# A change to a kernel

A Trainium2 kernel in raw Bass. Each change is traced through the code before it is run; then its result is given, and at the end why.

## The inputs

From the reference program:

~~~python
kernel_name = 'mk_gps_d2_gnn_r32_b128f1'
~~~

The reference program's inputs, by name, type and shape:

~~~text
x: float32 [625, 256]
src: int32 [20000]
dst: int32 [20000]
edge_attr_16: float32 [20000, 16]
edge_attr_4: float32 [20000, 4]
edge_type_8: int32 [20000]
L0_gnn_W1: float32 [8, 256, 256]
L0_gnn_self_w1: float32 [256, 256]
L0_gnn_b1: float32 [256]
L0_gnn_W2: float32 [8, 256, 256]
L0_gnn_self_w2: float32 [256, 256]
L0_gnn_b2: float32 [256]
L0_mix_Wqkv: float32 [768, 256]
L0_mix_bqkv: float32 [768]
L0_mix_Wproj: float32 [256, 256]
L0_mix_bproj: float32 [256]
L0_mix_temperature: float32 [1, 8, 1, 1]
L0_ffn_router_w: float32 [32, 256]
L0_ffn_router_b: float32 [32]
L0_ffn_W1: float32 [32, 256, 64]
L0_ffn_b1: float32 [32, 64]
L0_ffn_W2: float32 [32, 64, 256]
L0_ffn_b2: float32 [32, 256]
L1_gnn_W_up0: float32 [64, 64]
L1_gnn_W_up1: float32 [64, 64]
L1_gnn_M1: float32 [16, 64]
L1_gnn_M2: float32 [64, 64]
L1_gnn_M3: float32 [64, 64]
L1_gnn_M4: float32 [64, 256]
L1_gnn_W_lin0: float32 [64, 64]
L1_gnn_W_lin1: float32 [64, 64]
L1_gnn_Wsc0: float32 [64, 64]
L1_gnn_Wsc1: float32 [64, 64]
L1_gnn_Wc0: float32 [64, 5]
L1_gnn_Wc1: float32 [64, 4]
L1_gnn_WB0: float32 [64, 64]
L1_gnn_WB1: float32 [64, 64]
L1_gnn_gamma0: float32 [64]
L1_gnn_beta0: float32 [64]
L1_gnn_gamma1: float32 [64]
L1_mix_W_qkv: float32 [256, 384]
L1_mix_W_out: float32 [128, 256]
L1_mix_b_out: float32 [256]
L1_ffn_ln1_w: float32 [256]
L1_ffn_ln2_w: float32 [256]
L1_ffn_wq: float32 [256, 256]
L1_ffn_wk: float32 [128, 256]
L1_ffn_wv: float32 [128, 256]
L1_ffn_wo: float32 [256, 256]
L1_ffn_router_w: float32 [8, 256]
L1_ffn_w1: float32 [8, 682, 256]
L1_ffn_w2: float32 [8, 256, 682]
L1_ffn_w3: float32 [8, 682, 256]
~~~

## The kernel

This version passes the check below. Parts that the changes do not touch are left out, as marked.

~~~python
from contextlib import ExitStack
import numpy as np
import concourse.bass as bass
from concourse import mybir
F32 = mybir.dt.float32
I32 = mybir.dt.int32
ALU = mybir.AluOpType
ACT = mybir.ActivationFunctionType
AX = mybir.AxisListType
N = 625
P = 125
NT = N // P
D = 256
E = 20000
ET = 160
EP = ET * 128
GROUP = 4
BUFS = 4
GROUPS = ET // GROUP
ITER = BUFS * GROUP
LOOPS = ET // ITER
R = 8
PASSES = 3
CHUNKS = NT + 1
H0, HD0 = 8, 32
E0, HID0 = 32, 64
C = 64
H1, HD1 = 4, 32
NH, NKV, HD = 4, 2, 64
NE = 8
# ... lines 31 to 36 stand in the diff
ROWS = {}
_at = 0
for _name, _n in [("gnn_b1", D), ("gnn_b2", D), ("bqkv", 768), ("bproj", D), ("temp", H0),
                  ("router_b0", E0), ("b_out", D), ("ln1", D), ("ln2", D)]:
    ROWS[_name] = (_at, _n)
    _at += _n
NROWS = _at
class Kernel:
    def __init__(self):
        self.sem, self.buf = {}, {}
        self.dve_n = [0]
class Signal:
    def __init__(self, sem, base):
        self.sem, self.base = sem, base
class Chain:
    def __init__(self, eng, sem, n):
        self.eng, self.sem, self.n = eng, sem, n
    def step(self, instruction):
        instruction.then_inc(self.sem, 1)
        self.n[0] += 1
        self.eng.wait_ge(self.sem, self.n[0])
def nodes(t):
    return slice(t * P, (t + 1) * P)
def load_all(nc, K, A):
    S, B = K.sem, K.buf
    @K.block.sync
    def _(sp):
        sp.dma_start(B["x"][:], A["x"].rearrange("(t p) d -> p t d", p=P)).then_inc(S["x_loaded"], 16)
        sp.dma_start(B["rows"][:], A["rows"].partition_broadcast(P)).then_inc(S["rows_loaded"], 16)
        sp.dma_start(B["eint"][:], A["eint"]).then_inc(S["eint_loaded"], 16)
        sp.dma_start(B["dst_rows"][:], A["dst_rows"]).then_inc(S["eint_loaded"], 16)
# ... lines 68 to 73 left out
        sp.dma_start(B["router0"][:], A["router0"].rearrange("(c p) n -> p c n", p=128)).then_inc(S["ffn0_loaded"], 16)
        sp.dma_start(B["f1b"][:], A["f1b"]).then_inc(S["ffn0_loaded"], 16)
        sp.dma_start(B["f2b"][:], A["f2b"]).then_inc(S["ffn0_loaded"], 16)
        sp.dma_start(B["c64"][:], A["c64"]).then_inc(S["gnn1_loaded"], 16)
        sp.dma_start(B["m4"][0:C, :], A["m4"]).then_inc(S["gnn1_loaded"], 16)
        sp.dma_start(B["m4"][C:2 * C, :], A["m4"]).then_inc(S["gnn1_loaded"], 16)
        sp.dma_start(B["sh"][:], A["sh"]).then_inc(S["gnn1_loaded"], 16)
        sp.dma_start(B["r"][0:32, :], A["rbf"]).then_inc(S["rbf_loaded"], 16)
        sp.dma_start(B["wqkv1"][:], A["wqkv1"].rearrange("(c p) n -> p c n", p=128)).then_inc(S["mix1_loaded"], 16)
        sp.dma_start(B["wout1"][:], A["wout1"]).then_inc(S["mix1_loaded"], 16)
# ... lines 84 to 88 left out
    def _(pool):
        pool.memset(B["ident"][:], 0.0).then_inc(S["pool_chain"], 1)
        pool.memset(B["m123"][:], 0.0).then_inc(S["zeroed"], 1)
# ... lines 92 to 94 left out
        pool.affine_select(out=B["ident"][:], in_=B["ident"][:], compare_op=ALU.not_equal, fill=1.0, base=0,
                           pattern=[[-1, 128]], channel_multiplier=1).then_inc(S["consts"], 1)
        pool.affine_select(out=B["causal"][:, N - P:N], in_=B["causal"][:, N - P:N], compare_op=ALU.is_ge, fill=-1e30,
                           base=0, pattern=[[-1, P]], channel_multiplier=1).then_inc(S["consts"], 1)
        pool.iota(B["iota"][:], pattern=[[1, 2 * P]], base=0, channel_multiplier=0,
                  allow_small_or_imprecise_dtypes=True).then_inc(S["consts"], 1)
        pool.iota(B["count"][:], pattern=[[-1, E0]], base=E0, channel_multiplier=0,
                  allow_small_or_imprecise_dtypes=True).then_inc(S["consts"], 1)
    @K.block.scalar
    def _(act):
        act.wait_ge(S["zeroed"], 1)
        for g in range(2):
            act.dma_start(B["m123"][16 * g:16 * g + 16, 0, C * g:C * g + C], A["m1"]).then_inc(S["m123_loaded"], 16)
            act.dma_start(B["m123"][C * g:C * g + C, 1, C * g:C * g + C], A["m2"]).then_inc(S["m123_loaded"], 16)
            act.dma_start(B["m123"][C * g:C * g + C, 2, C * g:C * g + C], A["m3"]).then_inc(S["m123_loaded"], 16)
def row(K, name):
    at, n = ROWS[name]
    return K.buf["rows"][:, at:at + n]
def edge_indices(nc, K, PS):
    S, B = K.sem, K.buf
# ... lines 115 to 124 left out
    ones = K.tmp("ei_ones", [1, 128])
    stat_ps, first_ps = PS[0], PS[1]
    dve_sem, pe_sem = S["ei_dve"], S["ei_pe"]
    @K.block.vector
    def _(dve):
        ch = Chain(dve, S["dve_chain"], K.dve_n)
        dve.wait_ge(S["eint_loaded"], 32)
        ch.step(nc.vector.tensor_copy(rows_f[:], B["dst_rows"][:]))
# ... lines 133 to 142 left out
        ch.step(nc.vector.tensor_copy(cast[:], B["eint"][:]))
        nc.vector.tensor_copy(B["src_idx"][:], cast[:, 0, :])
        nc.vector.scalar_tensor_tensor(B["rel_idx"][:], cast[:, 1, :], float(N), cast[:, 0, :], ALU.mult, ALU.add)
# ... lines 146 to 151 left out
        nc.vector.tensor_scalar(B["spans"][:, 0, :], line[:, 2, :], flag[:, 0:1], None, ALU.max)
        for p in range(1, PASSES):
            nc.vector.memset(B["spans"][:, p, :], 1)
        nc.vector.tensor_scalar(B["npass"][:], flag[:, 0:1], float(PASSES - 1), 1.0, ALU.mult, ALU.add)
        nc.vector.tensor_scalar(B["chunk_at"][:, 0, :], first[:], float(D), None, ALU.mult)
# ... lines 157 to 160 left out
            nc.vector.tensor_scalar(B["dst_rel"][:, p, :], cast[:, 2, :], -float(2 * P * p), None, ALU.add)
        dve.wait_ge(pe_sem, 2)
        nc.vector.scalar_tensor_tensor(B["dst_rel"][:, 0, :].rearrange("e (g k) -> e g k", k=GROUP),
                                       first_ps[:, 0:GROUPS].unsqueeze(2).to_broadcast([128, GROUPS, GROUP]), -float(P),
                                       cast[:, 2, :].rearrange("e (g k) -> e g k", k=GROUP), ALU.mult, ALU.add)
    @K.block.tensor
    def _(pe):
        pe.wait_ge(S["consts"], 4)
        pe.wait_ge(dve_sem, 1)
        for a in range(3):
            last = nc.tensor.transpose(stat_ps[0:1, GROUPS * a:GROUPS * (a + 1)], stat[:, a:a + 1], B["ident"][0:GROUPS, 0:GROUPS])
        last.then_inc(pe_sem, 1)
        pe.wait_ge(dve_sem, 2)
        nc.tensor.matmul(first_ps[:, 0:GROUPS], ones[:], first[:], start=True, stop=True).then_inc(pe_sem, 1)
def layer_norm(nc, K, PS, tag, x, xn, xnT):
    S, B = K.sem, K.buf
# ... lines 177 to 184 left out
    turned = K.shared("turned", NT)
    @K.block.vector
    def _(dve):
        ch = Chain(dve, S["dve_chain"], K.dve_n)
# ... lines 189 to 200 left out
    def _(act):
        act.wait_ge(var_ready.sem, var_ready.base + 1)
        nc.scalar.activation(std[:], var[:], ACT.Sqrt).then_inc(std_ready.sem, 1)
        for t in range(NT):
            act.wait_ge(turned.sem, turned.base + t + 1)
            nc.scalar.copy(xnT[:, :, nodes(t)], PS[t][:, 0:2 * P].rearrange("p (c n) -> p c n", c=2))
    @K.block.tensor
    def _(pe):
        pe.wait_ge(S["consts"], 4)
        for t in range(NT):
            pe.wait_ge(xn_ready.sem, xn_ready.base + t + 1)
            for c in range(2):
                last = nc.tensor.transpose(PS[t][:, P * c:P * c + P], xn[:, t, 128 * c:128 * c + 128], B["ident"][0:P, 0:P])
            last.then_inc(turned.sem, 1)
def to_feature_major(nc, K, PS, tag, parts, out):
    B = K.buf
    turned = K.shared("turned", NT)
    @K.block.tensor
    def _(pe):
        for t in range(NT):
            for i, part in enumerate(parts(t)):
                last = nc.tensor.transpose(PS[t][:, P * i:P * i + P], part, B["ident"][0:P, 0:P])
            last.then_inc(turned.sem, 1)
    @K.block.scalar
    def _(act):
        for t in range(NT):
            act.wait_ge(turned.sem, turned.base + t + 1)
            k = len(parts(t))
            nc.scalar.copy(out[:, :, nodes(t)], PS[t][:, 0:k * P].rearrange("p (c n) -> p c n", c=k))
def rgcn_tables(nc, K, PS, tag, xT, W, self_w, loaded, table, bias, total):
    B = K.buf
    stage = K.tmp(f"{tag}_stage", [P, NT, R, D])
    made = K.shared("rows_made", (R // 2 + 1) * NT)
    stored = K.shared("rows_stored", 16 * NT)
    self_done = K.shared("self_done", NT)
    copied = [K.shared(f"rows_copied{i}", NT * R // 4) for i in range(2)]
    G = R // 2
# ... lines 238 to 256 left out
    def _(act):
        for n in range(0, NT * G, 2):
            act.wait_ge(made.sem, made.base + n + 1)
            t, g = n // G, n % G
            nc.scalar.copy(stage[:, t, 2 * g:2 * g + 2, :], PS[n % 4][0:P, 0:2 * D].rearrange("p (r d) -> p r d", r=2)).then_inc(copied[0].sem, 1)
    @K.block.vector
    def _(dve):
        for n in range(1, NT * G, 2):
            dve.wait_ge(made.sem, made.base + n + 1)
            t, g = n // G, n % G
            nc.vector.tensor_copy(stage[:, t, 2 * g:2 * g + 2, :], PS[n % 4][0:P, 0:2 * D].rearrange("p (r d) -> p r d", r=2)).then_inc(copied[1].sem, 1)
        for t in range(NT):
            dve.wait_ge(made.sem, made.base + NT * G + t + 1)
            nc.vector.tensor_tensor(total[:, t, :], PS[4 + t % 2][0:P, 0:D], bias, ALU.add).then_inc(self_done.sem, 1)
    @K.block.sync
    def _(sp):
        for t in range(NT):
            for c in range(2):
                sp.wait_ge(copied[c].sem, copied[c].base + (t + 1) * G // 2)
            sp.dma_start(table.rearrange("r n d -> n r d")[nodes(t)], stage[:, t, :, :]).then_inc(stored.sem, 16)
        sp.wait_ge(stored.sem, stored.base + 16 * NT)
# ... lines 278 to 287 left out
def gathers(nc, K, pool, base, table, index, idx, got, free, filled, extra=None):
    S = K.sem
# ... lines 290 to 293 left out
            pool.sem_inc(S["gate"], 1)
            nc.gpsimd.tensor_copy(idx[:, b, :], index[:, bass.ds(i * ITER + b * GROUP, GROUP)]).then_inc(S["idx_copied"], 1)
            pool.wait_ge(S["idx_copied"], (base + n) * BUFS + b + 1)
            pool.sem_inc(S["gate"], 1)
# ... lines 298 to 311 left out
    at, spans = place
# ... lines 313 to 316 left out
        last = nc.tensor.matmul(sums[0:P, bass.ds(at, D)], onehot(k)[:, 0:P], rows(k), start=False, stop=False, skip_group_check=True)
    last.then_inc(done, 1)
def rgcn_edges(nc, K, layer, table, total, relu, out, pieces):
    S, B = K.sem, K.buf
    tag = f"e{layer}"
    got = K.tmp(f"{tag}_got", [128, BUFS, GROUP, D])
# ... lines 323 to 325 left out
    free, filled, hot = ([S[f"{n}{b}"] for b in range(BUFS)] for n in ("free", "filled", "hot"))
    zeroed = K.shared("sums_zeroed", 1)
# ... lines 328 to 330 left out
    def _(pool):
        gathers(nc, K, pool, base_of(pool), table, B["rel_idx"], idx, got, free, filled)
    @K.block.vector
    def _(dve):
        base = base_of(dve)
# ... lines 336 to 340 left out
                    last = nc.vector.tensor_scalar(onehot[:, b, k, :], B["iota"][:], tile_scalar(B["dst_rel"], p, i * ITER + b * GROUP + k),
                                                   None, ALU.is_equal)
# ... lines 343 to 346 left out
        ch = Chain(dve, S["dve_chain"], K.dve_n)
# ... lines 348 to 354 left out
    def _(act):
        for slot in range(LOOPS):
            pieces["act"](slot)
    @K.block.tensor
    def _(pe):
        base = base_of(pe)
# ... lines 361 to 372 left out
    S, B = K.sem, K.buf
# ... lines 374 to 379 left out
    made, evacuated, added, squared, summed, rooted, ready, turned = (
        K.new(f"tq_{n}") for n in ("made", "evacuated", "added", "squared", "summed", "rooted", "ready", "turned"))
# ... lines 382 to 397 left out
                last = nc.tensor.transpose(PS[4 + t % 4][:, P * i:P * i + P], qkv[:, t, 128 * i:128 * i + 128], B["ident"][0:P, 0:P])
# ... lines 399 to 401 left out
        ch = Chain(dve, S["dve_chain"], K.dve_n)
# ... lines 403 to 436 left out
        self.nc, self.K, self.first, self.qkT, self.v1, self.sums = nc, K, first, qkT, v1, sums
        self.w = K.tmp(f"ta{first}_w", [P, 2, NT, N])
        self.score = [K.psum(f"ta{first}_score{i}", [P, 512]) for i in range(2)]
        self.py = K.psum(f"ta{first}_py", [P, 512])
        self.scored, self.weighted = (K.shared(n, TAYLOR * NT * 2) for n in ("scored", "weighted"))
        self.summed, self.taken = (K.shared(n, TAYLOR) for n in ("summed", "taken"))
# ... lines 443 to 445 left out
        nc, pe, K = self.nc, self.nc.tensor, self.K
# ... lines 447 to 470 left out
        nc, act, K = self.nc, self.nc.scalar, self.K
# ... lines 472 to 477 left out
                                     bias=K.buf["taylor_a"][:]).then_inc(self.weighted.sem, 1)
# ... lines 479 to 483 left out
    S, B = K.sem, K.buf
# ... lines 485 to 490 left out
    def _(pe):
        pe.wait_ge(vsum, 1)
        for t in range(NT):
            last = nc.tensor.matmul(PS[0][0:P, 0:H0 * (HD0 + 1)], const[:], v1[:, t, :, :].rearrange("p h d -> p (h d)"), start=(t == 0), stop=(t == NT - 1))
        last.then_inc(vsum, 1)
    @K.block.vector
    def _(dve):
        ch = Chain(dve, S["dve_chain"], K.dve_n)
# ... lines 499 to 509 left out
    S = K.sem
    made = K.shared("projected", NT)
    @K.block.tensor
    def _(pe):
        pe.wait_ge(loaded[0], loaded[1])
        for t in range(NT):
            k = W.shape[1]
            for c in range(k):
                last = nc.tensor.matmul(PS[t][0:P, 0:D], yT[:, c, nodes(t)], W[:, c, :], start=(c == 0), stop=(c == k - 1))
            last.then_inc(made.sem, 1)
    @K.block.vector
    def _(dve):
        ch = Chain(dve, S["dve_chain"], K.dve_n)
# ... lines 523 to 528 left out
def first_of(nc, ch, value, masked, score, best, count, width, out):
    ch.step(nc.vector.tensor_reduce(best[:], value[:], AX.X, ALU.max))
    ch.step(nc.vector.tensor_tensor(masked[:], value[:], best[:].unsqueeze(2).to_broadcast([P, NT, width]), ALU.is_equal))
    ch.step(nc.vector.tensor_tensor(score[:], masked[:], count[:, 0:width].unsqueeze(1).to_broadcast([P, NT, width]), ALU.mult))
    ch.step(nc.vector.tensor_reduce(best[:], score[:], AX.X, ALU.max))
    ch.step(nc.vector.tensor_tensor(out[:], score[:], best[:].unsqueeze(2).to_broadcast([P, NT, width]), ALU.is_equal))
def routed_ffn(nc, K, PS, x, xT, hidT, f2):
    S, B = K.sem, K.buf
    KC = E0 * HID0 // 128
    logits = K.tmp("rf_logits", [P, NT, E0])
    masked = K.tmp("rf_masked", [P, NT, E0])
    score = K.tmp("rf_score", [P, NT, E0])
    hot = K.tmp("rf_hot", [P, NT, E0])
    best = K.tmp("rf_best", [P, NT])
# ... lines 543 to 545 left out
    routed, chosen, turned, copied, made, rectified, masked_out, summed, taken, selected = (
        K.new(f"rf_{n}") for n in ("routed", "chosen", "turned", "copied", "made", "rectified", "masked_out", "summed", "taken", "selected"))
    halves = HALVES
# ... lines 549 to 553 left out
        nc.gpsimd.affine_select(out=sel[:], in_=sel[:], compare_op=ALU.is_ge, fill=0.0, base=0,
                                pattern=[[1, E0 * HID0]], channel_multiplier=-HID0).then_inc(selected, 1)
        pool.wait_ge(selected, 2)
        nc.gpsimd.affine_select(out=sel[:], in_=sel[:], compare_op=ALU.is_ge, fill=0.0, base=HID0 - 1,
                                pattern=[[-1, E0 * HID0]], channel_multiplier=HID0).then_inc(selected, 1)
# ... lines 559 to 563 left out
                last = nc.tensor.matmul(PS[0][0:P, E0 * t:E0 * t + E0], xT[:, c, nodes(t)], B["router0"][:, c, :], start=(c == 0), stop=(c == 1))
# ... lines 565 to 567 left out
            last = nc.tensor.transpose(PS[1][0:E0, P * t:P * t + P], hot[:, t, :], B["ident"][0:P, 0:P])
# ... lines 569 to 589 left out
    def _(act):
        for k in range(KC):
            for i, (lo, hi) in enumerate(halves):
                n = 2 * k + i
                act.wait_ge(made, n + 1)
                nc.scalar.activation(hidT[:, k, lo:hi], PS[n % 3][:, 0:hi - lo], ACT.Relu, bias=B["f1b"][:, k:k + 1]).then_inc(rectified, 1)
# ... lines 596 to 636 left out
    def _(act):
        for t in range(NT):
            act.wait_ge(turned, t + 1)
            nc.scalar.copy(hT[:, :, nodes(t)], PS[t][0:C, 0:4 * P].rearrange("p (c n) -> p c n", c=4)).then_inc(copied, 1)
    @K.block.vector
    def _(dve):
        for t in range(NT):
            dve.wait_ge(made, t + 1)
            nc.vector.tensor_copy(stage[:, t, :, :], PS[t][0:P, 0:D].rearrange("p (x c) -> p x c", x=4)).then_inc(staged, 1)
    @K.block.sync
    def _(sp):
        sp.wait_ge(staged, NT)
        sp.dma_start(table.rearrange("(t p) d -> p t d", p=P), stage[:].rearrange("p t x c -> p t (x c)")).then_inc(stored, 16)
        sp.wait_ge(stored, 16)
# ... lines 651 to 677 left out
def equivariant_edges(nc, K, table, r, msg_nodes):
    S, B = K.sem, K.buf
    G = GROUP
# ... lines 681 to 696 left out
    STEPS = 7
# ... lines 698 to 707 left out
    def _(pool):
        gathers(nc, K, pool, start(pool), table, B["src_idx"], idx, got, free, filled)
# ... lines 710 to 915 left out
def linear_attention(nc, K, PS, xT, outT):
    S, B = K.sem, K.buf
    F = H1 * HD1
# ... lines 919 to 987 left out
def rms_norm(nc, K, PS, tag, x, weight, out, outT):
# ... lines 989 to 995 left out
    ready = K.shared("normalised", NT)
    turned = K.shared("turned", NT)
# ... lines 998 to 1008 left out
    def _(act):
        act.wait_ge(ms_ready.sem, ms_ready.base + 1)
        nc.scalar.activation(std[:], ms[:], ACT.Sqrt).then_inc(std_ready.sem, 1)
        for t in range(NT):
            act.wait_ge(turned.sem, turned.base + t + 1)
            nc.scalar.copy(outT[:, :, nodes(t)], PS[t][:, 0:2 * P].rearrange("p (c n) -> p c n", c=2))
    @K.block.tensor
    def _(pe):
        for t in range(NT):
            pe.wait_ge(ready.sem, ready.base + t + 1)
            for c in range(2):
                last = nc.tensor.transpose(PS[t][:, P * c:P * c + P], out[:, t, 128 * c:128 * c + 128], B["ident"][0:P, 0:P])
            last.then_inc(turned.sem, 1)
def attention_qkv(nc, K, PS, xT, qT, kT, v):
# ... lines 1023 to 1026 left out
    made, taken, v_taken, ready, turned, turned_out = (K.new(f"aq_{n}") for n in ("made", "taken", "v_taken", "ready", "turned", "turned_out"))
# ... lines 1028 to 1068 left out
def causal_attention(nc, K, qT, kT, v, y):
# ... lines 1070 to 1078 left out
    scored, masked, topped, exped, turned, copied, summed, normed = (
# ... lines 1080 to 1082 left out
    def _(pe):
        def score(n):
            h, t = units[n]
            at, width = HD * (h // 2), (t + 1) * P
            if n >= 2:
                pe.wait_ge(masked, n - 1)
            for lo in range(0, width, 512):
                hi = min(lo + 512, width)
                last = nc.tensor.matmul(ps[n % 2][:, lo:hi], qT[at:at + HD, h % 2, nodes(t)], kT[at:at + HD, lo:hi], start=True, stop=True, tile_position=(at, 0))
            last.then_inc(scored, 1)
        def value(n):
            h, t = units[n]
            pe.wait_ge(exped, n + 1)
            if n >= 2:
                pe.wait_ge(copied, n - 1)
            for s in range(t + 1):
                bank, at = (pt[n % 2], P * s) if s < 4 else (pt4, 256 * (n % 2))
                last = nc.tensor.transpose(bank[:, at:at + P], probs[:, n % 2, nodes(s)], B["ident"][0:P, 0:P])
            last.then_inc(turned, 1)
# ... lines 1102 to 1106 left out
            last.then_inc(summed, 1)
# ... lines 1108 to 1113 left out
    def _(dve):
        ch = Chain(dve, S["dve_chain"], K.dve_n)
        def finish(n):
            h, t = units[n]
            dve.wait_ge(exped, n + 1)
            ch.step(nc.vector.reciprocal(top[:, n, 3:4], top[:, n, 2:3]))
            dve.wait_ge(summed, n + 1)
            nc.vector.tensor_scalar(y[:, t, HD * h:HD * h + HD], py[:, 0:HD], top[:, n, 3:4], None, ALU.mult).then_inc(normed, 1)
        for n, (h, t) in enumerate(units):
            width = (t + 1) * P
            dve.wait_ge(scored, n + 1)
            if n >= 2:
                dve.wait_ge(exped, n - 1)
            nc.vector.scalar_tensor_tensor(scores[:, n % 2, 0:width], ps[n % 2][:, 0:width], float(HD) ** -0.5, B["causal"][:, N - width:N], ALU.mult, ALU.add).then_inc(masked, 1)
            dve.wait_ge(masked, n + 1)
# ... lines 1129 to 1134 left out
    def _(act):
        for n, (h, t) in enumerate(units):
            width = (t + 1) * P
            act.wait_ge(topped, n + 1)
            if n >= 2:
                act.wait_ge(turned, n - 1)
            nc.scalar.activation(probs[:, n % 2, 0:width], scores[:, n % 2, 0:width], ACT.Exp, bias=top[:, n, 1:2], accum_out=top[:, n, 2:3]).then_inc(exped, 1)
            act.wait_ge(turned, n + 1)
            if n >= 2:
                act.wait_ge(summed, n - 1)
            k = min(t + 1, 4)
            first = nc.scalar.copy(probsT[:, n % 2, 0:k, :].rearrange("p s n -> p (s n)"), pt[n % 2][:, 0:k * P])
# ... lines 1147 to 1247 stand in the diff
        nc.scalar.activation(logits[:], logits[:], ACT.Exp).then_inc(exped, 1)
    @K.block.vector
    def _(dve):
# ... lines 1251 to 1256 stand in the diff
        nc.vector.tensor_tensor(logits[:], logits[:], wide(best), ALU.subtract).then_inc(ready, 1)
        dve.wait_ge(exped, 1)
# ... lines 1259 to 1280 stand in the diff
            for b in range(BUFS):
                S[f"{n}{b}"] = K.new(f"{n}{b}")
        def shared(name, total):
            if name not in signals:
                signals[name] = [K.new(name), 0]
            sem, base = signals[name]
            signals[name][1] += total
            return Signal(sem, base)
        K.shared = shared
        def keep(name, shape, dt=F32):
            t = whole.enter_context(nc.sbuf_tensor(name, shape, dt))
            B[name] = t
            return t
        def dram(name, shape):
# ... lines 1295 to 1329 stand in the diff
        B["W"] = wide_mem.enter_context(nc.sbuf_tensor("wide_weights", [128, 2, R, D], F32))
        early = whole.enter_context(ExitStack())
        for name, shape in (("self1", [128, 2, D]), ("self2", [128, 2, D]), ("wqkv0", [128, 2, 768]), ("wproj0", [128, 2, D])):
            B[name] = early.enter_context(nc.sbuf_tensor(name, shape, F32))
        table0, table1 = dram("table0", [R, N, D]), dram("table1", [R, N, D])
        class stage:
            def __enter__(self):
                self.mem = ExitStack()
                K.tmp = lambda name, shape, dt=F32: self.mem.enter_context(nc.sbuf_tensor(name, shape, dt))
                K.psum = lambda name, shape: self.mem.enter_context(nc.psum_tensor(name, shape, F32))
# ... lines 1340 to 1345 left out
        def finished():
            with stage() as _:
                stored = K.new("out_stored")
                @K.block.sync
                def _(sp):
                    sp.dma_start(out.rearrange("(t p) d -> p t d", p=P), K.last[:]).then_inc(stored, 16)
                    sp.wait_ge(stored, 16)
# ... lines 1353 to 1361 left out
        with ExitStack() as mix:
# ... lines 1363 to 1366 left out
                def _(sp):
                    for c in range(2):
                        sp.dma_start(B["W"][:, c, :, :], A["W2"][:, 128 * c:128 * c + 128, :].rearrange("r p n -> p r n")).then_inc(S["w2_loaded"], 16)
# ... lines 1370 to 1372 left out
            def both(one, other):
# ... lines 1374 to 1388 left out
                def _(sp):
                    sp.dma_start(B["W"][:].rearrange("p c r n -> p c (r n)"), A["f1"].rearrange("(c p) n -> p c n", p=128)).then_inc(S["ffn0_loaded"], 16)
# ... lines 1391 to 1408 left out
        with ExitStack() as ffn:
            hidT = ffn.enter_context(nc.sbuf_tensor("ffn_hidT", [128, E0 * HID0 // 128, N], F32))
# ... lines 1411 to 1413 left out
                def _(sp):
                    sp.dma_start(f2[:], A["f2"].rearrange("(c p) n -> p c n", p=128)).then_inc(S["f2_loaded"], 16)
# ... lines 1416 to 1421 left out
        up = dram("table2", [N, D])
        with ExitStack() as gnn:
            hT = gnn.enter_context(nc.sbuf_tensor("gnn_hT", [C, 4, N], F32))
            with stage() as banks:
                layer_norm(nc, K, banks(NT, "ln2"), "ln2", B["x"], B["h"], B["actT"])
            with stage() as banks:
                equivariant_tables(nc, K, banks(NT, "et"), B["h"], hT, up)
            with stage() as _:
                equivariant_edges(nc, K, up, B["r"], B["total"])
# ... lines 1431 to 1437 stand in the diff
            project_add(nc, K, banks(NT, "pl"), "pl", outT, B["wout1"][:].unsqueeze(1), (S["mix1_loaded"], 32),
# ... lines 1439 to 1450 stand in the diff
            with stage() as banks:
                attention_qkv(nc, K, banks(6, "aq"), B["actT"], qT, kT, v)
            with stage() as _:
                causal_attention(nc, K, qT, kT, v, B["h"])
            with stage() as banks:
# ... lines 1456 to 1468 stand in the diff
    import numpy as _np
    import concourse.bacc as _bacc
    from concourse import mybir as _mybir
    from concourse.bass_utils import run_bass_kernel_spmd as _run
    I = {k: _np.asarray(v) for k, v in inputs.items()}
    def padded(a, fill):
        return _np.concatenate([a, _np.full((EP - E,) + a.shape[1:], fill, a.dtype)])
    src, typ, dst = padded(I["src"], 0), padded(I["edge_type_8"], 0), padded(I["dst"], -1)
# ... lines 1477 to 1515 left out
~~~

## The check

Each version is built for the chip and then run in the instruction-level simulator with its race detector on. The run must end, and the outputs must be finite and agree with the reference within bounds. A version can fail by a data race, a semaphore race, a deadlock, NaN or inf, wrong values, a read of memory that it has not written, or a refusal by the build. The simulator fills memory that was never written with NaN and refuses most reads of bytes that still belong to an earlier tile.

## Change 1, to the kernel above

~~~diff
--- before.py
+++ after.py
@@ -31,6 +31,8 @@
 HID = 682
 HC = 114
 NC = 6
+TOP = 2
+WORK = (TOP * N + NE * 127) // 128
 TAYLOR = H0 // 2
 HALVES = ((0, 313), (313, N))
 STOP = None
@@ -1147,101 +1149,68 @@
             if t == 4:
                 first = nc.scalar.copy(probsT[:, n % 2, 4, :], pt4[:, 256 * (n % 2):256 * (n % 2) + P])
             first.then_inc(copied, 1)
-def mixture(nc, K, PS, A, flatT, weights, x, out):
-    S = K.sem
-    w13 = K.tmp("mx_w13", [128, 2, 2, 2, HID])
-    w2 = K.tmp("mx_w2", [HC, 2, NC, D])
-    hid = K.tmp("mx_hid", [HC, 2, NC, N])
-    gate = K.tmp("mx_gate", [HC, 2, 313])
-    loaded = [K.new(f"mx_loaded{b}") for b in range(2)]
-    made1, made3, gated, made_hid, summed, added = (K.new(f"mx_{n}") for n in ("made1", "made3", "gated", "made_hid", "summed", "added"))
-    halves = ((0, 313), (313, N))
-    last_rows = HID - (NC - 1) * HC
+def load_experts(nc, K, A, w13, w2):
     @K.block.sync
     def _(sp):
         for e in range(NE):
-            b = e % 2
-            if e >= 2:
-                sp.wait_ge(summed, (e - 1) * NT)
             for j, w in enumerate((A["e1"], A["e3"])):
-                sp.dma_start(w13[:, b, j, :, :], w[e].rearrange("(c p) n -> p c n", p=128)).then_inc(loaded[b], 16)
-            sp.dma_start(w2[:, b, 0:NC - 1, :], A["e2"][e, 0:(NC - 1) * HC, :].rearrange("(c p) d -> p c d", p=HC)).then_inc(loaded[b], 16)
-            sp.dma_start(w2[0:last_rows, b, NC - 1, :], A["e2"][e, (NC - 1) * HC:HID, :]).then_inc(loaded[b], 16)
-    def size(c):
-        return HC if c < NC - 1 else last_rows
-    @K.block.tensor
-    def _(pe):
-        def down(e):
-            b = e % 2
-            for t in range(NT):
-                g = e * NT + t
-                if g >= 2:
-                    pe.wait_ge(added, g - 1)
-                for c in range(NC):
-                    if t == 0:
-                        pe.wait_ge(made_hid, 2 * (e * NC + c + 1))
-                    last = nc.tensor.matmul(PS[6 + g % 2][0:P, 0:D], hid[0:size(c), b, c, nodes(t)], w2[0:size(c), b, c, :], start=(c == 0), stop=(c == NC - 1))
-                last.then_inc(summed, 1)
-        for e in range(NE):
-            b = e % 2
-            pe.wait_ge(loaded[b], 64 * (e // 2 + 1))
-            for c in range(NC):
-                for i, (lo, hi) in enumerate(halves):
-                    n = 2 * (e * NC + c) + i
-                    if n >= 3:
-                        pe.wait_ge(made_hid, n - 2)
-                    for j, made in ((0, made1), (1, made3)):
-                        for k in range(2):
-                            last = nc.tensor.matmul(PS[3 * j + n % 3][0:size(c), 0:hi - lo], w13[:, b, j, k, c * HC:c * HC + size(c)], flatT[:, k, lo:hi],
-                                                    start=(k == 0), stop=(k == 1))
-                        last.then_inc(made, 1)
-            if e >= 1:
-                down(e - 1)
-        down(NE - 1)
-    @K.block.scalar
-    def _(act):
-        for e in range(NE):
-            for c in range(NC):
-                for i, (lo, hi) in enumerate(halves):
-                    n = 2 * (e * NC + c) + i
-                    act.wait_ge(made1, n + 1)
-                    if n >= 2:
-                        act.wait_ge(made_hid, n - 1)
-                    nc.scalar.activation(gate[0:size(c), n % 2, 0:hi - lo], PS[n % 3][0:size(c), 0:hi - lo], ACT.Silu).then_inc(gated, 1)
-    @K.block.vector
-    def _(dve):
-        def combine(e):
-            for t in range(NT):
-                dve.wait_ge(summed, e * NT + t + 1)
-                if e >= 1:
-                    dve.wait_ge(added, (e - 1) * NT + t + 1)
-                nc.vector.scalar_tensor_tensor(out[:, t, :], PS[6 + (e * NT + t) % 2][0:P, 0:D], weights[:, t, e:e + 1], out[:, t, :], ALU.mult, ALU.add).then_inc(added, 1)
-        Chain(dve, S["dve_chain"], K.dve_n).step(nc.vector.tensor_tensor(out[:], x[:], out[:], ALU.add))
-        for e in range(NE):
-            for c in range(NC):
-                for i, (lo, hi) in enumerate(halves):
-                    n = 2 * (e * NC + c) + i
-                    dve.wait_ge(gated, n + 1)
-                    dve.wait_ge(made3, n + 1)
-                    if e >= 2 and c == 0:
-                        dve.wait_ge(summed, (e - 1) * NT)
-                    nc.vector.tensor_tensor(hid[0:size(c), e % 2, c, lo:hi], PS[3 + n % 3][0:size(c), 0:hi - lo], gate[0:size(c), n % 2, 0:hi - lo], ALU.mult).then_inc(made_hid, 1)
-            if e >= 1:
-                combine(e - 1)
-        combine(NE - 1)
-def route(nc, K, PS, xT, weights):
+                at = (2 * e + j) * 2 * HID
+                sp.dma_start(w13[:, at:at + 2 * HID].rearrange("p (c n) -> p c n", c=2), w[e].rearrange("(c p) n -> p c n", p=128)).then_inc(K.sem["experts_loaded"], 16)
+            at = e * NC * D
+            sp.dma_start(w2[:, at:at + (NC - 1) * D].rearrange("p (c d) -> p c d", d=D),
+                         A["e2"][e, 0:(NC - 1) * HC, :].rearrange("(c p) d -> p c d", p=HC)).then_inc(K.sem["experts_loaded"], 16)
+            sp.dma_start(w2[0:HID - (NC - 1) * HC, at + (NC - 1) * D:at + NC * D], A["e2"][e, (NC - 1) * HC:HID, :]).then_inc(K.sem["experts_loaded"], 16)
+def dispatch(nc, K, PS, xT, flat, flat_rows, share, slots, token_of, expert_of):
     S, B = K.sem, K.buf
-    names = "logits masked score hot rest hot2".split()
-    logits, masked, score, hot, rest, hot2 = (K.tmp(f"ro_{n}", [P, NT, NE]) for n in names)
-    best = K.tmp("ro_best", [P, NT])
-    total = K.tmp("ro_total", [P, NT])
-    routed, ready, exped = (K.new(f"ro_{n}") for n in ("routed", "ready", "exped"))
+    names = "logits masked score rest both rank full place inner".split()
+    logits, masked, score, rest, both, rank, full, place, inner = (K.tmp(f"di_{n}", [P, NT, NE]) for n in names)
+    pick = K.tmp("di_pick", [P, TOP, NT, NE])
+    chosen = K.tmp("di_chosen", [P, TOP, NT, NE])
+    best = K.tmp("di_best", [P, NT])
+    total = K.tmp("di_total", [P, NT])
+    tile = K.tmp("di_tile", [P, TOP, NT])
+    where = K.tmp("di_where", [P, TOP, NT])
+    upto = K.tmp("di_upto", [P, NT + 1, NE])
+    tiles = K.tmp("di_tiles", [P, NE])
+    base = K.tmp("di_base", [P, NE + 1])
+    begun = K.tmp("di_begun", [1, WORK, NE - 1])
+    expert = K.tmp("di_expert", [1, WORK])
+    node = K.tmp("di_node", [P, NT])
+    before = K.tmp("di_before", [P, P])
+    ones = K.tmp("di_ones", [P, P])
+    in_tile = K.tmp("di_in_tile", [P, TOP, NT, WORK])
+    at_place = K.tmp("di_at_place", [P, TOP, NT, 128])
+    routed, ready, exped, counting, counted, placing, placed, consts = (
+        K.new(f"di_{n}") for n in ("routed", "ready", "exped", "counting", "counted", "placing", "placed", "consts"))
+    @K.block.sync
+    def _(sp):
+        sp.dma_start(flat_rows.rearrange("(t p) d -> p t d", p=P), flat[:]).then_inc(S["flat_stored"], 16)
+        sp.wait_ge(S["flat_stored"], 16)
+    @K.block.gpsimd
+    def _(pool):
+        pool.iota(node[:], pattern=[[P, NT]], base=0, channel_multiplier=1, allow_small_or_imprecise_dtypes=True).then_inc(consts, 1)
+        pool.memset(ones[:], 1.0).then_inc(consts, 1)
+        pool.memset(before[:], 1.0).then_inc(consts, 1)
+        pool.wait_ge(consts, 3)
+        pool.affine_select(out=before[:], in_=before[:], compare_op=ALU.is_ge, fill=0.0, base=-1,
+                           pattern=[[1, P]], channel_multiplier=-1).then_inc(consts, 1)
     @K.block.tensor
     def _(pe):
         for t in range(NT):
             for c in range(2):
                 last = nc.tensor.matmul(PS[0][0:P, NE * t:NE * t + NE], xT[:, c, nodes(t)], B["router1"][:, c, :], start=(c == 0), stop=(c == 1))
         last.then_inc(routed, 1)
+        pe.wait_ge(consts, 4)
+        pe.wait_ge(counting, 1)
+        chosen_both = both[:].rearrange("p t e -> p (t e)")
+        nc.tensor.matmul(PS[1][0:P, 0:NT * NE], before[:], chosen_both, start=True, stop=True)
+        nc.tensor.matmul(PS[2][0:P, 0:NT * NE], ones[:], chosen_both, start=True, stop=True).then_inc(counted, 1)
+        pe.wait_ge(placing, 1)
+        for s in range(TOP):
+            for t in range(NT):
+                last = nc.tensor.matmul(PS[3][:, 0:WORK], at_place[:, s, t, :], in_tile[:, s, t, :], start=(s == 0 and t == 0),
+                                        stop=(s == TOP - 1 and t == NT - 1))
+        last.then_inc(placed, 1)
     @K.block.scalar
     def _(act):
         act.wait_ge(ready, 1)
@@ -1251,6 +1220,11 @@
         ch = Chain(dve, S["dve_chain"], K.dve_n)
         def wide(a):
             return a[:].unsqueeze(2).to_broadcast([P, NT, NE])
+        def both_choices(a):
+            return a[:].rearrange("p t e -> p (t e)").unsqueeze(1).to_broadcast([P, TOP, NT * NE])
+        def of_choice(a, out):
+            ch.step(nc.vector.tensor_tensor(chosen[:].rearrange("p s t e -> p s (t e)"), pick[:].rearrange("p s t e -> p s (t e)"), both_choices(a), ALU.mult))
+            ch.step(nc.vector.tensor_reduce(out[:].rearrange("p s t -> p (s t)"), chosen[:].rearrange("p s t e -> p (s t) e"), AX.X, ALU.add))
         dve.wait_ge(routed, 1)
         ch.step(nc.vector.tensor_copy(logits[:], PS[0][0:P, 0:NT * NE].rearrange("p (t e) -> p t e", t=NT)))
         ch.step(nc.vector.tensor_reduce(best[:], logits[:], AX.X, ALU.max))
@@ -1259,22 +1233,200 @@
         ch.step(nc.vector.tensor_reduce(total[:], logits[:], AX.X, ALU.add))
         ch.step(nc.vector.reciprocal(total[:], total[:]))
         ch.step(nc.vector.tensor_tensor(logits[:], logits[:], wide(total), ALU.mult))
-        first_of(nc, ch, logits, masked, score, best, B["count"], NE, hot)
-        ch.step(nc.vector.scalar_tensor_tensor(rest[:], hot[:], -2.0, logits[:], ALU.mult, ALU.add))
-        first_of(nc, ch, rest, masked, score, best, B["count"], NE, hot2)
-        ch.step(nc.vector.tensor_tensor(hot[:], hot[:], hot2[:], ALU.add))
-        ch.step(nc.vector.tensor_tensor(weights[:], hot[:], logits[:], ALU.mult))
-        ch.step(nc.vector.tensor_reduce(total[:], weights[:], AX.X, ALU.add))
+        first_of(nc, ch, logits, masked, score, best, B["count"], NE, pick[:, 0])
+        ch.step(nc.vector.scalar_tensor_tensor(rest[:], pick[:, 0], -2.0, logits[:], ALU.mult, ALU.add))
+        first_of(nc, ch, rest, masked, score, best, B["count"], NE, pick[:, 1])
+        nc.vector.tensor_tensor(both[:], pick[:, 0], pick[:, 1], ALU.add).then_inc(counting, 1)
+        of_choice(logits, share)
+        ch.step(nc.vector.tensor_tensor(total[:], share[:, 0, :], share[:, 1, :], ALU.add))
         ch.step(nc.vector.tensor_scalar(total[:], total[:], 1e-9, None, ALU.add))
         ch.step(nc.vector.reciprocal(total[:], total[:]))
-        ch.step(nc.vector.tensor_tensor(weights[:], weights[:], wide(total), ALU.mult))
+        nc.vector.tensor_tensor(share[:], share[:], total[:].unsqueeze(1).to_broadcast([P, TOP, NT]), ALU.mult)
+        dve.wait_ge(counted, 1)
+        ch.step(nc.vector.memset(upto[:, 0, :], 0.0))
+        for t in range(NT):
+            ch.step(nc.vector.tensor_tensor(upto[:, t + 1, :], PS[2][0:P, NE * t:NE * t + NE], upto[:, t, :], ALU.add))
+        ch.step(nc.vector.tensor_tensor(rank[:], PS[1][0:P, 0:NT * NE].rearrange("p (t e) -> p t e", t=NT), upto[:, 0:NT, :], ALU.add))
+        ch.step(nc.vector.tensor_scalar(tiles[:], upto[:, NT, :], 0.0, None, ALU.is_gt))
+        ch.step(nc.vector.tensor_scalar(full[:], rank[:], 128.0, None, ALU.is_ge))
+        for k in range(1, NT):
+            ch.step(nc.vector.scalar_tensor_tensor(tiles[:], upto[:, NT, :], 128.0 * k, tiles[:], ALU.is_gt, ALU.add))
+        for k in range(2, NT):
+            ch.step(nc.vector.scalar_tensor_tensor(full[:], rank[:], 128.0 * k, full[:], ALU.is_ge, ALU.add))
+        ch.step(nc.vector.memset(base[:, 0:1], 0.0))
+        for e in range(NE):
+            ch.step(nc.vector.tensor_tensor(base[:, e + 1:e + 2], base[:, e:e + 1], tiles[:, e:e + 1], ALU.add))
+        ch.step(nc.vector.tensor_tensor(place[:], full[:], base[:, 0:NE].unsqueeze(1).to_broadcast([P, NT, NE]), ALU.add))
+        ch.step(nc.vector.scalar_tensor_tensor(inner[:], full[:], -128.0, rank[:], ALU.mult, ALU.add))
+        of_choice(place, tile)
+        of_choice(inner, where)
+        counts = B["iota"][0:P, :]
+        ch.step(nc.vector.tensor_tensor(in_tile[:].rearrange("p s t w -> p (s t) w"), tile[:].rearrange("p s t -> p (s t)").unsqueeze(2).to_broadcast([P, TOP * NT, WORK]),
+                                        counts[:, 0:WORK].unsqueeze(1).to_broadcast([P, TOP * NT, WORK]), ALU.is_equal))
+        for s in range(TOP):
+            ch.step(nc.vector.tensor_tensor(in_tile[:, s], in_tile[:, s], node[:].unsqueeze(2).to_broadcast([P, NT, WORK]), ALU.mult))
+        nc.vector.tensor_tensor(at_place[:].rearrange("p s t q -> p (s t) q"), where[:].rearrange("p s t -> p (s t)").unsqueeze(2).to_broadcast([P, TOP * NT, 128]),
+                                counts[:, 0:128].unsqueeze(1).to_broadcast([P, TOP * NT, 128]), ALU.is_equal).then_inc(placing, 1)
+        ch.step(nc.vector.memset(slots[:], 0))
+        nc.vector.scalar_tensor_tensor(slots[0:P, :], tile[:].rearrange("p s t -> p (s t)"), 128.0, where[:].rearrange("p s t -> p (s t)"), ALU.mult, ALU.add)
+        ch.step(nc.vector.tensor_tensor(begun[:], base[0:1, 1:NE].unsqueeze(1).to_broadcast([1, WORK, NE - 1]),
+                                        counts[0:1, 0:WORK].unsqueeze(2).to_broadcast([1, WORK, NE - 1]), ALU.is_le))
+        ch.step(nc.vector.tensor_reduce(expert[:], begun[:], AX.X, ALU.add))
+        nc.vector.tensor_copy(expert_of[:], expert[:])
+        dve.wait_ge(placed, 1)
+        nc.vector.tensor_copy(token_of[:], PS[3][:, 0:WORK])
+def mixture(nc, K, w13, w2, flat_rows, results, share, slots, token_of, expert_of, x, out):
+    S, B = K.sem, K.buf
+    RING = 4
+    got = K.tmp("mx_got", [128, RING, D])
+    fT = K.tmp("mx_fT", [128, 2, 2, 128])
+    gate = K.tmp("mx_gate", [128, HID])
+    hid = K.tmp("mx_hid", [128, 2, HID])
+    hidT = K.tmp("mx_hidT", [HC, NC, 128])
+    y = K.tmp("mx_y", [128, 2, D])
+    a, b = K.psum("mx_a", [128, 1024]), K.psum("mx_b", [128, 1024])
+    ta, tb = K.psum("mx_ta", [128, 512]), K.psum("mx_tb", [128, 512])
+    down = [K.psum(f"mx_down{i}", [128, 512]) for i in range(2)]
+    got_sem = [K.new(f"mx_got{i}") for i in range(RING)]
+    stored = [K.new(f"mx_stored{i}") for i in range(2)]
+    made1, made3, gated, multiplied, turned, fT_ready, hid_turned, hidT_a, hidT_b, summed, taken, back = (
+        K.new(f"mx_{n}") for n in ("made1", "made3", "gated", "multiplied", "turned", "fT_ready", "hid_turned", "hidT_a", "hidT_b",
+                                   "summed", "taken", "back"))
+    last_rows = HID - (NC - 1) * HC
+    def size(c):
+        return HC if c < NC - 1 else last_rows
+    @K.block.gpsimd
+    def _(pool):
+        for w in range(WORK):
+            if w >= RING:
+                pool.wait_ge(turned, w - RING + 1)
+            nc.gpsimd.indirect_dma_start(got[:, w % RING, :], None, flat_rows,
+                                         bass.IndirectOffsetOnAxis(ap=token_of[:, w:w + 1], axis=0)).then_inc(got_sem[w % RING], 16)
+        for i in range(2):
+            pool.wait_ge(stored[i], 16 * ((WORK + 1 - i) // 2))
+        for i in range(TOP * NT):
+            nc.gpsimd.indirect_dma_start(w13[:, i * D:(i + 1) * D], None, results,
+                                         bass.IndirectOffsetOnAxis(ap=slots[:, i:i + 1], axis=0)).then_inc(back, 16)
+    @K.block.sync
+    def _(sp):
+        for w in range(WORK):
+            sp.wait_ge(taken, w + 1)
+            sp.dma_start(results[128 * w:128 * w + 128, :], y[:, w % 2, :]).then_inc(stored[w % 2], 16)
+    @K.block.tensor
+    def _(pe):
+        def up(w, j, e, bank, before, made):
+            if w >= 1:
+                pe.wait_ge(before, w)
+            for lo, hi in ((0, 512), (512, HID)):
+                for c in range(2):
+                    last = nc.tensor.matmul(bank[:, lo:hi], fT[:, w % 2, c, :], w13[:, bass.ds(e * (4 * HID) + (2 * j + c) * HID + lo, hi - lo)],
+                                            start=(c == 0), stop=(c == 1))
+            last.then_inc(made, 1)
+        def turn(w):
+            if w >= 1:
+                pe.wait_ge(fT_ready, w)
+            pe.wait_ge(got_sem[w % RING], 16 * (w // RING + 1))
+            for c in range(2):
+                last = nc.tensor.transpose(tb[:, 256 + 128 * c:384 + 128 * c], got[:, w % RING, 128 * c:128 * c + 128], B["ident"][:])
+            last.then_inc(turned, 1)
+        def turn_hidden(w):
+            pe.wait_ge(multiplied, w + 1)
+            if w >= 1:
+                pe.wait_ge(hidT_a, w)
+                pe.wait_ge(hidT_b, w)
+            for c in range(NC):
+                bank, at = (ta, 128 * c) if c < 4 else (tb, 128 * (c - 4))
+                last = nc.tensor.transpose(bank[0:size(c), at:at + 128], hid[:, w % 2, c * HC:c * HC + size(c)], B["ident"][:])
+            last.then_inc(hid_turned, 1)
+        def bring_down(w, e):
+            pe.wait_ge(hidT_a, w + 1)
+            pe.wait_ge(hidT_b, w + 1)
+            if w >= 2:
+                pe.wait_ge(taken, w - 1)
+            for c in range(NC):
+                last = nc.tensor.matmul(down[w % 2][:, 0:D], hidT[0:size(c), c, :], w2[0:size(c), bass.ds(e * (NC * D) + c * D, D)], start=(c == 0), stop=(c == NC - 1))
+            last.then_inc(summed, 1)
+        pe.wait_ge(S["experts_loaded"], 16 * 4 * NE)
+        turn(0)
+        e = [pe.value_load(expert_of[:, w:w + 1], min_val=0, max_val=NE - 1) for w in range(2)]
+        for w in range(WORK):
+            pe.wait_ge(fT_ready, w + 1)
+            up(w, 0, e[w], a, gated, made1)
+            if w >= 1:
+                turn_hidden(w - 1)
+            if w + 1 < WORK:
+                turn(w + 1)
+            up(w, 1, e[w], b, multiplied, made3)
+            if w + 2 < WORK:
+                e.append(pe.value_load(expert_of[:, w + 2:w + 3], min_val=0, max_val=NE - 1))
+            if w >= 1:
+                bring_down(w - 1, e[w - 1])
+        turn_hidden(WORK - 1)
+        bring_down(WORK - 1, e[WORK - 1])
+    @K.block.scalar
+    def _(act):
+        def copy_hidden(w):
+            act.wait_ge(hid_turned, w + 1)
+            if w >= 1:
+                act.wait_ge(summed, w)
+            nc.scalar.copy(hidT[:, 0:4, :].rearrange("p c n -> p (c n)"), ta[0:HC, :]).then_inc(hidT_a, 1)
+        for w in range(WORK):
+            act.wait_ge(made1, w + 1)
+            if w >= 1:
+                act.wait_ge(multiplied, w)
+            nc.scalar.activation(gate[:], a[:, 0:HID], ACT.Silu).then_inc(gated, 1)
+            if w >= 1:
+                copy_hidden(w - 1)
+        copy_hidden(WORK - 1)
+    @K.block.vector
+    def _(dve):
+        def copy_rows(w):
+            dve.wait_ge(turned, w + 1)
+            if w >= 2:
+                dve.wait_ge(made3, w - 1)
+            nc.vector.tensor_copy(fT[:, w % 2, :, :], tb[:, 256:512].rearrange("p (c n) -> p c n", c=2)).then_inc(fT_ready, 1)
+        def copy_hidden(w):
+            dve.wait_ge(hid_turned, w + 1)
+            if w + 2 < WORK:
+                dve.wait_ge(turned, w + 3)
+            if w >= 1:
+                dve.wait_ge(summed, w)
+            nc.vector.tensor_copy(hidT[0:HC, 4, :], tb[0:HC, 0:128])
+            nc.vector.tensor_copy(hidT[0:last_rows, 5, :], tb[0:last_rows, 128:256]).then_inc(hidT_b, 1)
+        def take(w):
+            dve.wait_ge(summed, w + 1)
+            if w >= 2:
+                dve.wait_ge(stored[w % 2], 16 * (w // 2))
+            nc.vector.tensor_copy(y[:, w % 2, :], down[w % 2][:, 0:D]).then_inc(taken, 1)
+        copy_rows(0)
+        ch = Chain(dve, S["dve_chain"], K.dve_n)
+        ch.step(nc.vector.tensor_tensor(out[:], x[:], out[:], ALU.add))
+        for w in range(WORK):
+            if w >= 1:
+                copy_hidden(w - 1)
+            if w + 1 < WORK:
+                copy_rows(w + 1)
+            dve.wait_ge(gated, w + 1)
+            dve.wait_ge(made3, w + 1)
+            if w >= 2:
+                dve.wait_ge(hid_turned, w - 1)
+            nc.vector.tensor_tensor(hid[:, w % 2, :], b[:, 0:HID], gate[:], ALU.mult).then_inc(multiplied, 1)
+            if w >= 1:
+                take(w - 1)
+        copy_hidden(WORK - 1)
+        take(WORK - 1)
+        dve.wait_ge(back, 16 * TOP * NT)
+        for s in range(TOP):
+            for t in range(NT):
+                last = nc.vector.scalar_tensor_tensor(out[:, t, :], w13[0:P, (s * NT + t) * D:(s * NT + t + 1) * D], share[:, s, t:t + 1], out[:, t, :], ALU.mult, ALU.add)
+            ch.step(last)
 def program(nc, A, out, stop=None):
     with ExitStack() as whole:
         K = Kernel()
         S, B = K.sem, K.buf
         K.new = lambda name: whole.enter_context(nc.semaphore(name))
         for name in ("x_loaded rows_loaded eint_loaded w1_loaded w2_loaded mix0_loaded ffn0_loaded f2_loaded gnn1_loaded mix1_loaded attn_loaded "
-                     "gate idx_copied m123_loaded rbf_loaded zeroed pool_chain consts dve_chain act_chain ei_dve ei_pe").split():
+                     "experts_loaded flat_stored gate idx_copied m123_loaded rbf_loaded zeroed pool_chain consts dve_chain act_chain ei_dve ei_pe").split():
             S[name] = K.new(name)
         signals = {}
         for n in ("free", "filled", "hot"):
@@ -1295,35 +1447,26 @@
             return nc.dram_tensor(name, shape, F32).ap()
         keep("x", [P, NT, D])
         keep("rows", [P, NROWS])
-        keep("eint", [128, 3, ET], I32)
-        keep("dst_rows", [GROUPS, GROUP * 128], I32)
-        keep("src_idx", [128, ET], I32)
-        keep("rel_idx", [128, ET], I32)
-        keep("dst_rel", [128, PASSES, ET])
-        keep("chunk_at", [1, PASSES, GROUPS], I32)
-        keep("npass", [1, 1], I32)
-        keep("spans", [1, PASSES, GROUPS], I32)
         keep("ident", [128, 128])
         keep("causal", [P, N])
         keep("iota", [128, 2 * P])
         keep("count", [P, E0])
-        keep("router0", [128, 2, E0])
-        keep("f1b", [128, E0 * HID0 // 128])
-        keep("f2b", [E0, D])
-        keep("c64", [C, 8 * C + 12])
-        keep("m4", [2 * C, 4 * C])
-        keep("m123", [128, 3, 128])
-        keep("sh", [128, ET, 4])
-        keep("wqkv1", [128, 2, 384])
-        keep("wout1", [128, D])
         keep("wattn", [128, 2, 512])
         keep("wo", [128, 2, D])
         keep("router1", [128, 2, NE])
         keep("rope", [P, 2, NT, HD])
         keep("actT", [128, 2, N])
-        keep("total", [P, NT, D])
-        keep("taylor_a", [P, 1])
         keep("h", [P, NT, D])
+        graph = whole.enter_context(ExitStack())
+        for name, shape, dt in (
+                ("eint", [128, 3, ET], I32), ("dst_rows", [GROUPS, GROUP * 128], I32), ("src_idx", [128, ET], I32),
+                ("rel_idx", [128, ET], I32), ("dst_rel", [128, PASSES, ET], F32), ("chunk_at", [1, PASSES, GROUPS], I32),
+                ("npass", [1, 1], I32), ("spans", [1, PASSES, GROUPS], I32), ("router0", [128, 2, E0], F32),
+                ("f1b", [128, E0 * HID0 // 128], F32), ("f2b", [E0, D], F32), ("c64", [C, 8 * C + 12], F32),
+                ("m4", [2 * C, 4 * C], F32), ("m123", [128, 3, 128], F32), ("sh", [128, ET, 4], F32),
+                ("wqkv1", [128, 2, 384], F32), ("wout1", [128, D], F32), ("total", [P, NT, D], F32),
+                ("taylor_a", [P, 1], F32)):
+            B[name] = graph.enter_context(nc.sbuf_tensor(name, shape, dt))
         edge_mem = whole.enter_context(ExitStack())
         B["r"] = edge_mem.enter_context(nc.sbuf_tensor("edge_units", [128, EP // 2], F32))
         wide_mem = whole.enter_context(ExitStack())
@@ -1431,7 +1574,7 @@
             with stage() as banks:
                 equivariant_nodes(nc, K, banks(8, "eq"), B["total"], hT, B["x"])
         edge_mem.close()
-        outT = whole.enter_context(nc.sbuf_tensor("la_outT", [128, 1, N], F32))
+        outT = graph.enter_context(nc.sbuf_tensor("la_outT", [128, 1, N], F32))
         with stage() as banks:
             linear_attention(nc, K, banks(8, "la"), B["actT"], outT)
         with stage() as banks:
@@ -1439,12 +1582,16 @@
                         lambda t: [B["x"][:, t, :], row(K, "b_out")], B["x"])
         if stop == "x3":
             return finished()
+        graph.close()
         xn = whole.enter_context(nc.sbuf_tensor("attn_xn", [P, NT, D], F32))
+        w13 = whole.enter_context(nc.sbuf_tensor("experts_w13", [128, NE * 4 * HID], F32))
+        w2 = whole.enter_context(nc.sbuf_tensor("experts_w2", [HC, NE * NC * D], F32))
         with ExitStack() as attn:
             qT = attn.enter_context(nc.sbuf_tensor("attn_qT", [128, 2, N], F32))
             kT = attn.enter_context(nc.sbuf_tensor("attn_kT", [128, N], F32))
             v = attn.enter_context(nc.sbuf_tensor("attn_v", [P, NT, NKV * HD], F32))
             with stage() as banks:
+                load_experts(nc, K, A, w13, w2)
                 layer_norm(nc, K, banks(NT, "ln3"), "ln3", B["x"], xn, B["actT"])
             with stage() as banks:
                 rms_norm(nc, K, banks(NT, "rn1"), "rn1", xn, row(K, "ln1"), B["h"], B["actT"])
@@ -1456,13 +1603,17 @@
                 to_feature_major(nc, K, banks(NT, "ay"), "ay", lambda t: [B["h"][:, t, 0:128], B["h"][:, t, 128:256]], B["actT"])
             with stage() as banks:
                 project_add(nc, K, banks(NT, "pa"), "pa", B["actT"], B["wo"], (S["attn_loaded"], 64), lambda t: [xn[:, t, :]], xn)
-        weights = whole.enter_context(nc.sbuf_tensor("moe_weights", [P, NT, NE], F32))
+        share = whole.enter_context(nc.sbuf_tensor("moe_share", [P, TOP, NT], F32))
+        slots = whole.enter_context(nc.sbuf_tensor("moe_slots", [128, TOP * NT], I32))
+        token_of = whole.enter_context(nc.sbuf_tensor("moe_token_of", [128, WORK], I32))
+        expert_of = whole.enter_context(nc.sbuf_tensor("moe_expert_of", [1, WORK], I32))
+        flat_rows, results = dram("flat_rows", [N, D]), dram("expert_results", [WORK * 128, D])
         with stage() as banks:
             rms_norm(nc, K, banks(NT, "rn2"), "rn2", xn, row(K, "ln2"), B["h"], B["actT"])
         with stage() as banks:
-            route(nc, K, banks(1, "ro"), B["actT"], weights)
-        with stage() as banks:
-            mixture(nc, K, banks(8, "mx"), A, B["actT"], weights, B["x"], xn)
+            dispatch(nc, K, banks(4, "di"), B["actT"], B["h"], flat_rows, share, slots, token_of, expert_of)
+        with stage() as _:
+            mixture(nc, K, w13, w2, flat_rows, results, share, slots, token_of, expert_of, B["x"], xn)
         K.last = xn
         finished()
 def kernel(**inputs):
~~~

### Trace

1. The diff, in order.
   - `TOP = 2`, `WORK = (1250 + 1016) // 128 = 17`.
   - Old `mixture` and `route` go; `load_experts`, `dispatch` and a new `mixture` come.
   - `load_experts`: 32 DMAs into `w13`, `w2`, semaphore `experts_loaded`.
   - `dispatch`: PS[0..3], eight `di_` semaphores, `flat_rows`, `share`, `slots`, `token_of`, `expert_of`.
   - `mixture`: ring of 4, PSUM `a`, `b`, `ta`, `tb`, `down`, DRAM `results`, reuse of `w13`.
   - `program`: two named semaphores, the `graph` stack, `outT` moved, new allocations and calls.

2. Space with all experts resident. `w13` is 8·4·682·4 = 87296 bytes, `w2` is 8·6·256·4 = 49152. The kept tensors are x 5120, rows 2344·4 = 9376, ident 512, causal 2500, iota 1000, count 128, wattn 4096, wo 2048, router1 64, rope 2560, actT 5000, h 5120: 37524. With xn 5120 the base is 179092. Attention adds 5000 + 2500 + 2560, giving 189152. The temporaries of `attention_qkv` are left out, so that peak cannot be formed; 23840 bytes remain of the 208 KiB that the Trainium skill's SBUF page gives as usable. `mixture` adds 4096 + 2048 + 2728 + 5456 + 3072 + 2048 = 19448 and about 216 for indices: near 198760, over 14 KB free.

3. PSUM in `mixture`: `a` and `b` take two banks each, `ta`, `tb` and two `down` one each: 8 exactly. `up` splits at 512, so each matmul stays in one bank.

4. Does `graph.close()` free bytes that are still used? The names moved are edge, FFN, GNN and mix1 tensors, and `taylor_a`. After the close the printed calls use x, h, actT, rows, ident, causal, wattn, wo, router1, rope, iota, count. `outT` is last read by `project_add` before the close. Nothing printed reads a freed name.

5. Who writes the experts before PE reads? Each expert issues 4 DMAs; 8·4·16 = 512, and `pe.wait_ge(S["experts_loaded"], 16 * 4 * NE)` is the full total, so no partial sum is trusted. The offset for e, j, c is `(2e+j)·2·HID + c·HID`, matching `e * (4 * HID) + (2 * j + c) * HID + lo`; e = 7 ends at 21824, the width. The last `w2` chunk has 112 rows, written and read as 0:112.

6. Router constants. `before` keeps 1 where q − p − 1 ≥ 0, so `before` as lhsT counts earlier nodes; `ones` gives totals. DVE never waits on the local `consts`, yet reads `node`. Is that a race? It reads after `counted`, which PE raises after `pe.wait_ge(consts, 4)`. That chain orders it. PS[1] has no increment of its own, but the Trainium skill's TensorE page says matmuls complete in program order, so `counted` covers it.

7. Counting. rank ≤ 624, so `full` sums k = 1..4; `tiles` sums k = 0..4 for counts to 625. The sum of ceilings is at most 17. Tile 16 is the last and `in_tile` covers w = 0..16. `begun` has seven comparisons: expert ≤ 7, and an empty expert is skipped because equal bases both count. Unused places give token 0, a real row. `slots` gets a memset on 128 rows with a step, then rows 0..124; the maximum is 16·128 + 127 = 2175 < 2176. The accumulation in PS[3] has one start at s = t = 0 and one stop at the end, with no other matmul in that bank between.

8. `both` and the scaled `share` are issued without a step. `both` reads `pick[:, 1]` after the stepped `first_of`, and PE waits on `counting`. `share` is read next only in the following stage. `at_place` signals `placing` after the `in_tile` steps were waited for. `token_of` is copied after `placed`.

9. Gather ring. For w = 4 Pool waits `turned` ≥ 1, for w = 16 ≥ 13: slot w−4 has been transposed. Each slot has its own semaphore and PE waits 16, 32, ..., 80 on slot 0, the next gather there being issued only after the previous was used. `flat_rows` was stored under a wait of 16 in the earlier stage.

10. Bank `tb` carries both row transposes (256:512) and hidden chunks 4, 5. Can PE write it while DVE reads?
    - PE, trip w: `turn_hidden(w-1)`, then `turn(w+1)`. At w = 5: hid_turned reaches 5, turned reaches 7.
    - DVE `copy_hidden(4)` waits hid_turned ≥ 5 and, since 6 < 17, turned ≥ 7. It reads only after both writers. `copy_rows(6)` waits turned ≥ 7.
    - The next PE write is `turn_hidden(5)`, behind fT_ready ≥ 7, multiplied ≥ 6 and hidT_b ≥ 5, together after both copies.
    - At trip 16 no `turn` follows and `copy_hidden(15)` drops the wait (17 < 17 is false). The final `turn_hidden(16)` waits hidT_b ≥ 16.
    The bank is clean.

11. Other reuse. `a`: gated ≥ w. `b`: multiplied ≥ w. `ta`: hidT_a. `down`: taken ≥ w−1, so user w−2 is done. `fT`: made3 ≥ w−1, later than made1. `hid`: hid_turned ≥ w−1. `gate`: multiplied ≥ w. `hidT`: both copiers wait summed ≥ w. `y`: stored[w%2] ≥ 16·(w//2), and store w is issued only after take w, so the count is exact.

12. Hang? Trip w: DVE's `copy_hidden(w-1)` needs turned = w+2, whose `turn(w+1)` needs fT_ready ≥ w+1 from DVE trip w−1. `up(w,1)` needs multiplied ≥ w, also trip w−1. `bring_down(w-1)` needs copies DVE makes before waiting made3. `take(w-1)` comes after. First trip: `turn(0)`, `copy_rows(0)`, `up`, `turn(1)` flow. No cycle.

13. `w13` as gather destination: Pool waits stored[0] ≥ 144 and stored[1] ≥ 128 (9 and 8 stores). The first of those follows taken 17, which follows summed 17, behind the last PE read. `back` has 10 gathers and DVE waits for 160, the full total. The last sums read 125 rows, s = 1 after a step.

14. `value_load` keeps values two ahead; about four are live at once. Semaphores grow by 17 net; the total is not printed.

15. Forecast. No fault was found. The riskiest access is the shared `tb` bank, closed by `dve.wait_ge(turned, w + 3)`; the reuse of `w13` is closed by the `stored` waits. What is left is unseen space in the attention stages and the semaphore total. A pass is expected.

Verdict before the run: it passes the check (chance of passing: 80 in 100).

### Result

The version passed the check.

## Why change 1 passed

A near version failed with a data race:

~~~text
PsumBankConflict: PSUM bank conflict (core 0): DVE READ(mx_tb) and the earlier PE WRITE(mx_tb) both use PSUM bank 5, partitions 0-31, and nothing orders them: the earlier instruction is PE instruction #2013 and engine DVE is only synchronized with PE instructions through #2011.
Prior Instruction I-17236 :  PE Matmult out=[dt.float32@mx_tb_set+384:[[512, 128], [1, 128]]] in=[dt.float32@ident_set:[[128, 128], [1, 128]], dt.float32@mx_got_set+640:[[1024, 128], [1, 128]]] start_tensor_calc=True stop_tensor_calc=True is_transpose=True tile_size=(128, 128) tile_position=(0, 0)  update:S[mx_turned]++1
[cut]
~~~

From that version to this one:

~~~diff
--- before.py
+++ after.py
@@ -1388,4 +1388,6 @@
         def copy_hidden(w):
             dve.wait_ge(hid_turned, w + 1)
+            if w + 2 < WORK:
+                dve.wait_ge(turned, w + 3)
             if w >= 1:
                 dve.wait_ge(summed, w)
~~~

The place most likely to break is `mx_tb`, one PSUM bank with two uses: columns 0:256 take hidden chunks 4 and 5, columns 256:512 the turned rows. On trip w PE issues `turn_hidden(w-1)` and then `turn(w+1)`. `hid_turned` is raised between them, so on that count alone DVE could read the bank while the row transposes still write it.

`dve.wait_ge(turned, w + 3)` in `copy_hidden(w)` closes this. PE's `turn(w + 2)`, issued right after `turn_hidden(w)`, raises `turned` to w + 3. PE's next write, `turn_hidden(w + 1)`, waits for `hidT_b` ≥ w + 1 and, through PE's earlier `fT_ready` wait, for the row copy. The guard `w + 2 < WORK` drops the wait only where no such `turn` exists. It makes no cycle: `turn(w + 2)` needs `fT_ready` ≥ w + 2, which `copy_rows(w + 1)` raised a trip earlier.

The near version lacks exactly these two lines. Its message names a DVE read of `mx_tb` against PE #2013, a transpose to `mx_tb_set+384` that updates `mx_turned`, with DVE synchronized only through #2011, likely the last hidden transpose. The columns differ, but the Trainium skill's PSUM page makes bank × quadrant the unit of collision, and the message says the same.

On a chip. No chip run of this version is shown, and a pass in the simulator leaves that open.

The trace in hindsight. The forecast was right. Step 10 decided it: it ran trip 5 and found `copy_hidden(4)` held until `turned` ≥ 7, after `turn(6)`; step 12 showed that this wait makes no cycle. Recounted: 8 banks, 512 for the expert loads, 17 work tiles, stores 144 and 128, 10 gathers giving 160, and a net 17 semaphores (28 added, 11 removed) all stand. Step 2 left the `attention_qkv` peak open because its temporaries are left out, and step 14 left the semaphore total open; the build's acceptance settles both.

To carry over. When one PSUM bank holds results of two kinds of PE write, check that each reader on another engine waits for every PE write already issued to that bank, not just the one whose columns it reads, and that the next write waits for the reader.
